# Software-pipelined step order for the interaction and MLP stages, per-table loads of the one-hot ids, and a new Vector and SP issue order

A Trainium2 kernel in raw Bass, reviewed for correctness before it was run.

## The reference

~~~python
import numpy as np
import jax
import jax.numpy as jnp
def _softmax(x, axis=-1):
    return jax.nn.softmax(x, axis=axis)
def _gelu(x):
    return jax.nn.gelu(x, approximate=True)
def _silu(x):
    return jax.nn.silu(x)
def _sigmoid(x):
    return jax.nn.sigmoid(x)
def _layernorm(x, axis=-1, eps=1e-05):
    m = jnp.mean(x, axis=axis, keepdims=True)
    v = jnp.var(x, axis=axis, keepdims=True)
    return (x - m) / jnp.sqrt(v + eps)
def _scatter_add(tgt, idx, src, axis=0):
    return tgt.at[idx].add(src)
def _segment_sum(src, seg, n):
    return jax.ops.segment_sum(src, seg, n)
kernel_name = 'mk_dlrm_tower_d1_rec_r8_d43d44'
def setup_inputs(seed: int=0):
    np.random.seed(seed)
    _w = jnp.asarray
    def _rec_inputs():
        import jax
        import jax.numpy as jnp
        _tk = jax.random.key(seed)
        ids = jnp.stack([jax.random.randint(jax.random.fold_in(_tk, 200 + f), (512,), 0, v, jnp.int32) for f, v in enumerate([12500, 125000, 1000, 1250, 12500, 12500, 1000, 1000, 1000, 1250, 1250, 12500, 12500, 1000, 12500, 1250, 12500, 12500, 12500, 1000, 1000, 1000, 1000, 1000, 1000, 1000])], axis=1)
        tbl_0 = 0.05 * jax.random.normal(jax.random.fold_in(_tk, 500 + 0), (12500, 128), jnp.float32)
        tbl_1 = 0.05 * jax.random.normal(jax.random.fold_in(_tk, 500 + 1), (125000, 128), jnp.float32)
        tbl_2 = 0.05 * jax.random.normal(jax.random.fold_in(_tk, 500 + 2), (1000, 128), jnp.float32)
        tbl_3 = 0.05 * jax.random.normal(jax.random.fold_in(_tk, 500 + 3), (1250, 128), jnp.float32)
        tbl_4 = 0.05 * jax.random.normal(jax.random.fold_in(_tk, 500 + 4), (12500, 128), jnp.float32)
        tbl_5 = 0.05 * jax.random.normal(jax.random.fold_in(_tk, 500 + 5), (12500, 128), jnp.float32)
        tbl_6 = 0.05 * jax.random.normal(jax.random.fold_in(_tk, 500 + 6), (1000, 128), jnp.float32)
        tbl_7 = 0.05 * jax.random.normal(jax.random.fold_in(_tk, 500 + 7), (1000, 128), jnp.float32)
        tbl_8 = 0.05 * jax.random.normal(jax.random.fold_in(_tk, 500 + 8), (1000, 128), jnp.float32)
        tbl_9 = 0.05 * jax.random.normal(jax.random.fold_in(_tk, 500 + 9), (1250, 128), jnp.float32)
        tbl_10 = 0.05 * jax.random.normal(jax.random.fold_in(_tk, 500 + 10), (1250, 128), jnp.float32)
        tbl_11 = 0.05 * jax.random.normal(jax.random.fold_in(_tk, 500 + 11), (12500, 128), jnp.float32)
        tbl_12 = 0.05 * jax.random.normal(jax.random.fold_in(_tk, 500 + 12), (12500, 128), jnp.float32)
        tbl_13 = 0.05 * jax.random.normal(jax.random.fold_in(_tk, 500 + 13), (1000, 128), jnp.float32)
        tbl_14 = 0.05 * jax.random.normal(jax.random.fold_in(_tk, 500 + 14), (12500, 128), jnp.float32)
        tbl_15 = 0.05 * jax.random.normal(jax.random.fold_in(_tk, 500 + 15), (1250, 128), jnp.float32)
        tbl_16 = 0.05 * jax.random.normal(jax.random.fold_in(_tk, 500 + 16), (12500, 128), jnp.float32)
        tbl_17 = 0.05 * jax.random.normal(jax.random.fold_in(_tk, 500 + 17), (12500, 128), jnp.float32)
        tbl_18 = 0.05 * jax.random.normal(jax.random.fold_in(_tk, 500 + 18), (12500, 128), jnp.float32)
        tbl_19 = 0.05 * jax.random.normal(jax.random.fold_in(_tk, 500 + 19), (1000, 128), jnp.float32)
        tbl_20 = 0.05 * jax.random.normal(jax.random.fold_in(_tk, 500 + 20), (1000, 128), jnp.float32)
        tbl_21 = 0.05 * jax.random.normal(jax.random.fold_in(_tk, 500 + 21), (1000, 128), jnp.float32)
        tbl_22 = 0.05 * jax.random.normal(jax.random.fold_in(_tk, 500 + 22), (1000, 128), jnp.float32)
        tbl_23 = 0.05 * jax.random.normal(jax.random.fold_in(_tk, 500 + 23), (1000, 128), jnp.float32)
        tbl_24 = 0.05 * jax.random.normal(jax.random.fold_in(_tk, 500 + 24), (1000, 128), jnp.float32)
        tbl_25 = 0.05 * jax.random.normal(jax.random.fold_in(_tk, 500 + 25), (1000, 128), jnp.float32)
        _rk = jax.random.fold_in(_tk, 7)
        r_bottom_output = -0.000520686 + 1.00062 * jax.random.normal(jax.random.fold_in(_rk, 101), (512, 128), jnp.float32)
        W_top1 = 0.0456912 * jax.random.normal(jax.random.fold_in(_tk, 801), (479, 512), jnp.float32)
        W_top2 = 0.0441942 * jax.random.normal(jax.random.fold_in(_tk, 802), (512, 256), jnp.float32)
        W_top3 = 0.0625 * jax.random.normal(jax.random.fold_in(_tk, 803), (256, 1), jnp.float32)
        b_top1 = jnp.zeros((512,), jnp.float32)
        b_top2 = jnp.zeros((256,), jnp.float32)
        return (r_bottom_output, ids, tbl_0, tbl_1, tbl_2, tbl_3, tbl_4, tbl_5, tbl_6, tbl_7, tbl_8, tbl_9, tbl_10, tbl_11, tbl_12, tbl_13, tbl_14, tbl_15, tbl_16, tbl_17, tbl_18, tbl_19, tbl_20, tbl_21, tbl_22, tbl_23, tbl_24, tbl_25, W_top1, b_top1, W_top2, b_top2, W_top3)
    r_bottom_output, ids, tbl_0, tbl_1, tbl_2, tbl_3, tbl_4, tbl_5, tbl_6, tbl_7, tbl_8, tbl_9, tbl_10, tbl_11, tbl_12, tbl_13, tbl_14, tbl_15, tbl_16, tbl_17, tbl_18, tbl_19, tbl_20, tbl_21, tbl_22, tbl_23, tbl_24, tbl_25, W_top1, b_top1, W_top2, b_top2, W_top3 = _rec_inputs()
    def _L0_rec_setup():
        import jax, jax.numpy as jnp
        import numpy as np
        NUM_FEATURES = 27
        _TRIU_I, _TRIU_J = np.triu_indices(NUM_FEATURES, k=1)
        key = jax.random.key(seed)
        k1, k2 = jax.random.split(key)
        bottom_output = jax.random.normal(k1, (2048, 128), dtype=jnp.float32)
        embeddings = jax.random.normal(k2, (2048, 26, 128), dtype=jnp.float32)
        return {'bottom_output': bottom_output, 'embeddings': embeddings}
    _L0_rec_all = _L0_rec_setup()
    _L0_rec_in = {k: v for k, v in _L0_rec_all.items() if k in ()}
    del _L0_rec_all
    return {'r_bottom_output': r_bottom_output, 'ids': ids, 'tbl_0': tbl_0, 'tbl_1': tbl_1, 'tbl_2': tbl_2, 'tbl_3': tbl_3, 'tbl_4': tbl_4, 'tbl_5': tbl_5, 'tbl_6': tbl_6, 'tbl_7': tbl_7, 'tbl_8': tbl_8, 'tbl_9': tbl_9, 'tbl_10': tbl_10, 'tbl_11': tbl_11, 'tbl_12': tbl_12, 'tbl_13': tbl_13, 'tbl_14': tbl_14, 'tbl_15': tbl_15, 'tbl_16': tbl_16, 'tbl_17': tbl_17, 'tbl_18': tbl_18, 'tbl_19': tbl_19, 'tbl_20': tbl_20, 'tbl_21': tbl_21, 'tbl_22': tbl_22, 'tbl_23': tbl_23, 'tbl_24': tbl_24, 'tbl_25': tbl_25, 'W_top1': W_top1, 'b_top1': b_top1, 'W_top2': W_top2, 'b_top2': b_top2, 'W_top3': W_top3}
def reference(r_bottom_output, ids, tbl_0, tbl_1, tbl_2, tbl_3, tbl_4, tbl_5, tbl_6, tbl_7, tbl_8, tbl_9, tbl_10, tbl_11, tbl_12, tbl_13, tbl_14, tbl_15, tbl_16, tbl_17, tbl_18, tbl_19, tbl_20, tbl_21, tbl_22, tbl_23, tbl_24, tbl_25, W_top1, b_top1, W_top2, b_top2, W_top3):
    import jax
    import jax.numpy as jnp
    def _L0_rec_ref(bottom_output, embeddings):
        import jax, jax.numpy as jnp
        import numpy as np
        NUM_FEATURES = 27
        _TRIU_I, _TRIU_J = np.triu_indices(NUM_FEATURES, k=1)
        all_emb = jnp.concatenate([bottom_output[:, None, :], embeddings], axis=1)
        gram = jnp.einsum('bfd,bgd->bfg', all_emb, all_emb)
        return gram[:, _TRIU_I, _TRIU_J]
    e = jnp.stack([tbl_0[ids[:, 0]], tbl_1[ids[:, 1]], tbl_2[ids[:, 2]], tbl_3[ids[:, 3]], tbl_4[ids[:, 4]], tbl_5[ids[:, 5]], tbl_6[ids[:, 6]], tbl_7[ids[:, 7]], tbl_8[ids[:, 8]], tbl_9[ids[:, 9]], tbl_10[ids[:, 10]], tbl_11[ids[:, 11]], tbl_12[ids[:, 12]], tbl_13[ids[:, 13]], tbl_14[ids[:, 14]], tbl_15[ids[:, 15]], tbl_16[ids[:, 16]], tbl_17[ids[:, 17]], tbl_18[ids[:, 18]], tbl_19[ids[:, 19]], tbl_20[ids[:, 20]], tbl_21[ids[:, 21]], tbl_22[ids[:, 22]], tbl_23[ids[:, 23]], tbl_24[ids[:, 24]], tbl_25[ids[:, 25]]], axis=1)
    z = _L0_rec_ref(r_bottom_output, e)
    z = z.reshape(z.shape[0], -1)
    h = jnp.concatenate([z, r_bottom_output], axis=1)
    h = jnp.maximum(h @ W_top1 + b_top1, 0.0)
    h = jnp.maximum(h @ W_top2 + b_top2, 0.0)
    y = h @ W_top3
    return y
_drawn_inputs = setup_inputs
def setup_inputs(seed=0):
    import zlib
    import numpy as np
    out = dict(_drawn_inputs(seed))
    spreads = {'b_top1': (0.0, 0.1), 'b_top2': (0.0, 0.1)}
    factors = {}
    for name, (base, spread) in spreads.items():
        noise = np.random.default_rng([zlib.crc32(name.encode()), seed]).standard_normal(out[name].shape)
        drawn = base * np.exp(spread * noise) if base else spread * noise
        out[name] = jnp.asarray(drawn.astype(out[name].dtype))
    for name, factor in factors.items():
        out[name] = (out[name] * factor).astype(out[name].dtype)
    return out
~~~

## The kernel before

This version passed the check below.

~~~python
from contextlib import ExitStack
import concourse.bass as bass
from concourse import mybir
F32 = mybir.dt.float32
F32R = mybir.dt.float32r
I32 = mybir.dt.int32
ALU = mybir.AluOpType
ACT = mybir.ActivationFunctionType
P = 128
B = 512
D = 128
TILES = B // P
LAST = TILES - 1
VOCAB = [12500, 125000, 1000, 1250, 12500, 12500, 1000, 1000, 1000, 1250, 1250, 12500, 12500, 1000, 12500, 1250, 12500,
         12500, 12500, 1000, 1000, 1000, 1000, 1000, 1000, 1000]
NTAB = len(VOCAB)
NF = NTAB + 1
PAIRS = NF * (NF - 1) // 2
CHUNKS = 8
TROWS = 1000
TP = TROWS // CHUNKS
ONEHOT = 6
ONEHOT_TABLES = [f for f in range(NTAB) if VOCAB[f] == TROWS][:ONEHOT]
GATHER_TABLES = [f for f in range(NTAB) if f not in ONEHOT_TABLES]
SLOT_TABLE = [None] + ONEHOT_TABLES + GATHER_TABLES
GATHERED = len(GATHER_TABLES)
FIRST_GATHERED = 1 + ONEHOT
QUADS = (GATHERED + 3) // 4
SLOT = 32
PACK = P // SLOT
HALF = 64
NMM = HALF // PACK
COLS = NF - 1
KG = (COLS + 3) // 4
H1, H2 = 512, 256
N1, N2 = H1 // P, H2 // P
LATE_QUADS = 1
EARLY_COLS = FIRST_GATHERED + 4 * (QUADS - LATE_QUADS) - 1
LATE_COLS = COLS - EARLY_COLS
EARLY_KG = EARLY_COLS // 4
def quad_slots(q):
    first = FIRST_GATHERED + 4 * q
    return range(first, min(first + 4, NF))
def plan():
    steps = [("bottom", 0, 0)]
    for i in range(max(ONEHOT, QUADS)):
        if i < ONEHOT:
            steps.append(("onehot", 0, i))
        if i < QUADS:
            steps.append(("quad", 0, i))
    for t in range(1, TILES):
        prev = [("gram", t - 1, 0), ("gram", t - 1, 1), ("layer1", t - 1, 0), ("layer2", t - 1, 0), ("layer3", t - 1, 0)]
        for q in range(QUADS):
            if t == LAST and q == QUADS - 1:
                steps += prev
                prev = []
                steps.append(("gram", LAST, 0))
            elif prev:
                steps.append(prev.pop(0))
            steps.append(("quad", t, q))
        steps += prev
    return steps + [("gram", LAST, 1), ("late_gram", LAST, 0), ("early_layer1", LAST, 0), ("late_layer1", LAST, 0),
                    ("late_layer2", LAST, 0), ("late_layer3", LAST, 0)]
STEPS = plan()
TURNS = [s for s in STEPS if s[0] in ("bottom", "onehot", "quad", "late_gram")]
def turn(step, t, i):
    return TURNS.index((step, t, i))
def last_turn(t):
    return max(n for n, (step, u, q) in enumerate(TURNS)
               if u == t and step != "late_gram" and not (t == LAST and q >= QUADS - LATE_QUADS))
def build(nc, bottom, ids, ids_onehot, tables, w1_pairs, w1_bottom, b1, w2, b2, w3, out):
    ctx = ExitStack()
    with ctx:
        def sb(name, shape, dt=F32):
            return ctx.enter_context(nc.sbuf_tensor(name, shape, dt))
        def ps(name, shape, dt=F32):
            return ctx.enter_context(nc.psum_tensor(name, shape, dt))
        def sem(name):
            return ctx.enter_context(nc.semaphore(name))
        idx = sb("idx", [P, TILES, NTAB], I32)
        idb = sb("idb", [TP, ONEHOT, B], I32)
        rowid = sb("rowid", [TP, CHUNKS])
        raw = sb("raw", [TP, 2, CHUNKS, D])
        hi = sb("hi", [TP, 2, CHUNKS, D], F32R)
        lo = sb("lo", [TP, 2, CHUNKS, D], F32R)
        pick = sb("pick", [TP, CHUNKS, B], F32R)
        bot = sb("bot", [P, TILES, D])
        emb = sb("emb", [P, 2, GATHERED, D])
        embT = sb("embT", [P, B, SLOT])
        pairs = sb("pairs", [P, KG, B])
        w1p = sb("w1p", [P, KG, H1])
        w1b = sb("w1b", [P, H1])
        w2s = sb("w2s", [P, N1, H2])
        w3s = sb("w3s", [P, N2])
        b1s = sb("b1s", [P, N1])
        b2s = sb("b2s", [P, N2])
        h1 = sb("h1", [P, 2, N1, P])
        h2 = sb("h2", [P, 2, N2, P])
        y = sb("y", [1, B])
        ident = sb("ident", [P, P])
        turn_ps = ps("turn_ps", [P, 2, 4, P])
        gram_ps = ps("gram_ps", [P, NMM, P])
        h1_ps = ps("h1_ps", [P, N1, P])
        h2_ps = ps("h2_ps", [P, 4, P])
        s_idx = sem("s_idx")
        s_idb = sem("s_idb")
        s_bottom = sem("s_bottom")
        s_raw = [sem(f"s_raw_{b}") for b in range(2)]
        s_w1 = sem("s_w1")
        s_w2 = sem("s_w2")
        s_gather = [[sem(f"s_gather_{t}_{q}") for q in range(QUADS)] for t in range(TILES)]
        s_ident0 = sem("s_ident0")
        s_ident = sem("s_ident")
        s_rowid = sem("s_rowid")
        s_pad = sem("s_pad")
        s_hi = sem("s_hi")
        s_lo = sem("s_lo")
        s_pick = sem("s_pick")
        s_picked = sem("s_picked")
        s_turn = sem("s_turn")
        s_turnD = sem("s_turnD")
        s_turnA = sem("s_turnA")
        s_gram = sem("s_gram")
        s_pairD = sem("s_pairD")
        s_pairA = sem("s_pairA")
        s_h1mm = sem("s_h1mm")
        s_h1 = sem("s_h1")
        s_h2mm = sem("s_h2mm")
        s_h2 = sem("s_h2")
        s_ymm = sem("s_ymm")
        s_y = sem("s_y")
        s_last1mm = sem("s_last1mm")
        s_last1D = sem("s_last1D")
        s_last1A = sem("s_last1A")
        s_last2mm = sem("s_last2mm")
        s_last2D = sem("s_last2D")
        s_last2A = sem("s_last2A")
        s_out = sem("s_out")
        block = ctx.enter_context(nc.Block())
        def load_table(eng, k):
            f = ONEHOT_TABLES[k]
            src = tables[f].rearrange("(p c) d -> p c d", c=CHUNKS)
            whole = TP // 16 * 16
            eng.dma_start(raw[0:whole, k % 2], src[0:whole]).then_inc(s_raw[k % 2], 16)
            eng.dma_start(raw[whole:TP, k % 2], src[whole:TP]).then_inc(s_raw[k % 2], 16)
        @block.sync
        def _(sp):
            sp.dma_start(idx[:], ids.rearrange("(t p) f -> p t f", p=P)).then_inc(s_idx, 16)
            load_table(sp, 0)
            sp.dma_start(bot[:], bottom.rearrange("(t p) d -> p t d", p=P)).then_inc(s_bottom, 16)
            load_table(sp, 1)
            for k in range(2, ONEHOT):
                sp.wait_ge(s_lo, k - 1)
                load_table(sp, k)
                if k == 3:
                    sp.dma_start(w1p[:], w1_pairs).then_inc(s_w1, 16)
            sp.dma_start(w1b[:], w1_bottom).then_inc(s_w1, 16)
            sp.dma_start(b1s[:], b1).then_inc(s_w1, 16)
            sp.dma_start(w2s[:], w2.rearrange("(k p) n -> p k n", p=P)).then_inc(s_w2, 16)
            sp.dma_start(b2s[:], b2).then_inc(s_w2, 16)
            sp.dma_start(w3s[:], w3).then_inc(s_w2, 16)
            sp.wait_ge(s_y, TILES)
            sp.dma_start(out.rearrange("b o -> o b"), y[:]).then_inc(s_out, 16)
            sp.wait_ge(s_out, 16)
        @block.gpsimd
        def _(pool):
            nc.gpsimd.memset(ident[:], 0.0).then_inc(s_ident0, 1)
            nc.gpsimd.iota(rowid[:], [[1, CHUNKS]], base=0, channel_multiplier=CHUNKS,
                           allow_small_or_imprecise_dtypes=True).then_inc(s_rowid, 1)
            pool.wait_ge(s_ident0, 1)
            nc.gpsimd.affine_select(out=ident[:], in_=ident[:], compare_op=ALU.not_equal, fill=1.0, base=0,
                                    pattern=[[-1, P]], channel_multiplier=1).then_inc(s_ident, 1)
            pool.wait_ge(s_idx, 16)
            for t in range(TILES):
                for q in range(QUADS):
                    if t >= 2:
                        pool.wait_ge(s_turn, turn("quad", t - 2, q) + 1)
                    for slot in quad_slots(q):
                        f = SLOT_TABLE[slot]
                        pool.indirect_dma_start(
                            emb[:, t % 2, slot - FIRST_GATHERED, :], None, tables[f],
                            bass.IndirectOffsetOnAxis(ap=idx[:, t, f:f + 1], axis=0),
                        ).then_inc(s_gather[t][q], 16)
        def wait_turns(eng, n):
            eng.wait_ge(s_turnD, n // 2 + 1)
            if n:
                eng.wait_ge(s_turnA, (n + 1) // 2)
        @block.tensor
        def _(pe):
            def bank_free(n):
                if n >= 2:
                    pe.wait_ge(s_turnA if n % 2 else s_turnD, n // 2)
            def turn_bottom(n):
                bank_free(n)
                pe.wait_ge(s_ident, 1)
                pe.wait_ge(s_bottom, 16)
                for t in range(TILES):
                    last = nc.tensor.transpose(turn_ps[:, n % 2, t, :], bot[:, t, :], ident[:])
                last.then_inc(s_turn, 1)
            def turn_quad(n, t, q):
                bank_free(n)
                slots = quad_slots(q)
                pe.wait_ge(s_gather[t][q], 16 * len(slots))
                for k, slot in enumerate(slots):
                    last = nc.tensor.transpose(turn_ps[:, n % 2, k, :], emb[:, t % 2, slot - FIRST_GATHERED, :], ident[:])
                last.then_inc(s_turn, 1)
            def onehot(n, k):
                bank_free(n)
                pe.wait_ge(s_hi, k + 1)
                pe.wait_ge(s_lo, k + 1)
                acc = turn_ps[:, n % 2, :, :].rearrange("p t b -> p (t b)")
                for c in range(CHUNKS):
                    pe.wait_ge(s_pick, k * CHUNKS + c + 1)
                    nc.tensor.matmul(acc, hi[:, k % 2, c, :], pick[:, c, :], start=(c == 0), stop=False)
                    last = nc.tensor.matmul(acc, lo[:, k % 2, c, :], pick[:, c, :], start=False, stop=(c == CHUNKS - 1))
                    if c < CHUNKS - 1:
                        last.then_inc(s_picked, 1)
                last.then_inc(s_turn, 1)
            def gram(t, h):
                g = 2 * t + h
                wait_turns(pe, last_turn(t))
                if t == 0:
                    pe.wait_ge(s_pad, 1)
                if g:
                    pe.wait_ge(s_pairD, g)
                    pe.wait_ge(s_pairA, g)
                cols = EARLY_COLS if t == LAST else COLS
                for m in range(NMM):
                    b0 = t * P + h * HALF + m * PACK
                    last = nc.tensor.matmul(gram_ps[:, m, 0:PACK * cols],
                                            embT[:, b0:b0 + PACK, :].rearrange("p b s -> p (b s)"),
                                            embT[:, b0:b0 + PACK, 1:1 + cols], start=True, stop=True)
                last.then_inc(s_gram, 1)
            def late_gram(n):
                bank_free(n)
                wait_turns(pe, turn("quad", LAST, QUADS - 1))
                w = PACK * LATE_COLS
                bank = turn_ps[:, n % 2, :, :].rearrange("p t b -> p (t b)")
                for m in range(P // PACK):
                    b0 = LAST * P + m * PACK
                    last = nc.tensor.matmul(bank[:, m * w:(m + 1) * w],
                                            embT[:, b0:b0 + PACK, :].rearrange("p b s -> p (b s)"),
                                            embT[:, b0:b0 + PACK, 1 + EARLY_COLS:NF], start=True, stop=True)
                last.then_inc(s_turn, 1)
            def layer1_part(acc, t, n, first, end):
                bs = slice(t * P, (t + 1) * P)
                ns = slice(n * P, (n + 1) * P)
                for g in range(first, end):
                    rows = P if g < 0 else min(4, COLS - 4 * g) * SLOT
                    last = nc.tensor.matmul(acc, w1b[:, ns] if g < 0 else w1p[0:rows, g, ns],
                                            embT[:, bs, 0] if g < 0 else pairs[0:rows, g, bs],
                                            start=(g < 0), stop=(g == KG - 1))
                return last
            def layer1(t):
                if t == 0:
                    pe.wait_ge(s_w1, 48)
                pe.wait_ge(s_pairD, 2 * t + 2)
                pe.wait_ge(s_pairA, 2 * t + 2)
                if t:
                    pe.wait_ge(s_h1, N1 * t)
                for n in range(N1):
                    last = layer1_part(h1_ps[:, n, :], t, n, -1, KG)
                last.then_inc(s_h1mm, 1)
            def layer2(t):
                if t == 0:
                    pe.wait_ge(s_w2, 48)
                pe.wait_ge(s_h1, N1 * (t + 1))
                if t:
                    pe.wait_ge(s_h2, N2 * t)
                    pe.wait_ge(s_y, t)
                for n in range(N2):
                    for k in range(N1):
                        last = nc.tensor.matmul(h2_ps[:, n, :], w2s[:, k, n * P:(n + 1) * P], h1[:, t % 2, k, :],
                                                start=(k == 0), stop=(k == N1 - 1))
                last.then_inc(s_h2mm, 1)
            def layer3(t):
                pe.wait_ge(s_h2, N2 * (t + 1))
                for k in range(N2):
                    last = nc.tensor.matmul(h2_ps[0:1, N2, :], w3s[:, k:k + 1], h2[:, t % 2, k, :],
                                            start=(k == 0), stop=(k == N2 - 1))
                last.then_inc(s_ymm, 1)
            last1 = [gram_ps[:, 4 * n, :] for n in range(N1)]
            last2 = [h2_ps[:, 0, :], h1_ps[:, 0, :]]
            for step, t, i in STEPS:
                if step == "bottom":
                    turn_bottom(turn(step, t, i))
                if step == "onehot":
                    onehot(turn(step, t, i), i)
                if step == "quad":
                    turn_quad(turn(step, t, i), t, i)
                if step == "gram":
                    gram(t, i)
                if step == "layer1":
                    layer1(t)
                if step == "layer2":
                    layer2(t)
                if step == "layer3":
                    layer3(t)
                if step == "late_gram":
                    late_gram(turn(step, t, i))
                if step == "early_layer1":
                    pe.wait_ge(s_pairD, 2 * TILES)
                    pe.wait_ge(s_pairA, 2 * TILES)
                    for n in range(N1):
                        layer1_part(last1[n], t, n, -1, EARLY_KG)
                if step == "late_layer1":
                    pe.wait_ge(s_pairD, 2 * TILES + 1)
                    pe.wait_ge(s_pairA, 2 * TILES + 1)
                    for n in range(N1):
                        layer1_part(last1[n], t, n, EARLY_KG, KG).then_inc(s_last1mm, 1)
                if step == "late_layer2":
                    pe.wait_ge(s_h2, N2 * LAST)
                    pe.wait_ge(s_y, LAST)
                    for k in range(N1):
                        pe.wait_ge(s_last1A if k % 2 else s_last1D, k // 2 + 1)
                        for n in range(N2):
                            last = nc.tensor.matmul(last2[n], w2s[:, k, n * P:(n + 1) * P], h1[:, t % 2, k, :],
                                                    start=(k == 0), stop=(k == N1 - 1))
                            if k == N1 - 1:
                                last.then_inc(s_last2mm, 1)
                if step == "late_layer3":
                    for k in range(N2):
                        pe.wait_ge(s_last2A if k % 2 else s_last2D, 1)
                        last = nc.tensor.matmul(gram_ps[0:1, 0, :], w3s[:, k:k + 1], h2[:, t % 2, k, :],
                                                start=(k == 0), stop=(k == N2 - 1))
                    last.then_inc(s_ymm, 1)
        def move_turned(copy, n, step, t, i, done):
            if step == "bottom":
                src, dst = turn_ps[:, n % 2, :, :].rearrange("p t b -> p (t b)"), embT[:, :, 0]
            elif step == "onehot":
                src, dst = turn_ps[:, n % 2, :, :].rearrange("p t b -> p (t b)"), embT[:, :, 1 + i]
            else:
                slots = quad_slots(i)
                src = turn_ps[:, n % 2, 0:len(slots), :]
                dst = embT[:, t * P:(t + 1) * P, slots[0]:slots[-1] + 1].rearrange("p b s -> p s b")
            copy(dst, src).then_inc(done, 1)
        def move_pairs(copy, products, b0, nb, samples, first_col, end_col, done):
            cols = end_col - first_col
            for s in samples:
                for r in range(4):
                    own = [c for c in range(first_col, end_col) if c % 4 == r]
                    if not own:
                        continue
                    at = s * cols + own[0] - first_col
                    src = products[s * SLOT:(s + 1) * SLOT, :, at:at + 4 * (len(own) - 1) + 1:4]
                    dst = pairs[r * SLOT:(r + 1) * SLOT, own[0] // 4:own[0] // 4 + len(own), b0 + s:b0 + nb:PACK]
                    last = copy(dst.rearrange("p g m -> p m g"), src)
            last.then_inc(done, 1)
        def move_gram(copy, t, h, samples, done):
            cols = EARLY_COLS if t == LAST else COLS
            move_pairs(copy, gram_ps[:, :, 0:PACK * cols], t * P + h * HALF, HALF, samples, 0, cols, done)
        def move_late(copy, n, samples, done):
            w = PACK * LATE_COLS
            bank = turn_ps[:, n % 2, :, :].rearrange("p t b -> p (t b)")[:, 0:w * (P // PACK)]
            move_pairs(copy, bank.rearrange("p (m w) -> p m w", w=w), LAST * P, P, samples, EARLY_COLS, COLS, done)
        @block.vector
        def _(dve):
            def prepare(k):
                for c in range(CHUNKS):
                    if k:
                        if c < CHUNKS - 1:
                            dve.wait_ge(s_picked, (k - 1) * (CHUNKS - 1) + c + 1)
                        else:
                            dve.wait_ge(s_turn, turn("onehot", 0, k - 1) + 1)
                    nc.vector.tensor_scalar(pick[:, c, :], idb[:, k, :], rowid[:, c:c + 1], None,
                                            ALU.is_equal).then_inc(s_pick, 1)
            def low_parts(k):
                dve.wait_ge(s_hi, k + 1)
                nc.vector.tensor_tensor(lo[:, k % 2], raw[:, k % 2], hi[:, k % 2], ALU.subtract).then_inc(s_lo, 1)
            dve.wait_ge(s_rowid, 1)
            dve.wait_ge(s_idb, 16)
            prepare(0)
            low_parts(0)
            for step, t, i in STEPS:
                if step == "onehot" and i + 1 < ONEHOT:
                    prepare(i + 1)
                    low_parts(i + 1)
                if step == "onehot" and i == 0:
                    nc.vector.memset(embT[:, :, NF:SLOT], 0.0)
                    nc.vector.memset(embT[:, LAST * P:B, 1 + EARLY_COLS:NF], 0.0).then_inc(s_pad, 1)
                if step in ("bottom", "onehot", "quad"):
                    n = turn(step, t, i)
                    if n % 2 == 0:
                        dve.wait_ge(s_turn, n + 1)
                        if step == "quad" and t == LAST and i >= QUADS - LATE_QUADS:
                            dve.wait_ge(s_pad, 1)
                            dve.wait_ge(s_gram, 2 * TILES)
                        move_turned(nc.vector.tensor_copy, n, step, t, i, s_turnD)
                if step == "gram":
                    dve.wait_ge(s_gram, 2 * t + i + 1)
                    move_gram(nc.vector.tensor_copy, t, i, (0, 1), s_pairD)
                if step == "late_gram":
                    n = turn(step, t, i)
                    dve.wait_ge(s_turn, n + 1)
                    move_late(nc.vector.tensor_copy, n, (0, 1), s_pairD)
                if step == "late_layer1":
                    for n in range(0, N1, 2):
                        dve.wait_ge(s_last1mm, n + 1)
                        nc.vector.tensor_scalar(h1[:, t % 2, n, :], gram_ps[:, 4 * n, :], b1s[:, n:n + 1], 0.0,
                                                ALU.add, ALU.max).then_inc(s_last1D, 1)
                if step == "late_layer2":
                    dve.wait_ge(s_last2mm, 1)
                    nc.vector.tensor_scalar(h2[:, t % 2, 0, :], h2_ps[:, 0, :], b2s[:, 0:1], 0.0,
                                            ALU.add, ALU.max).then_inc(s_last2D, 1)
                if step == "late_layer3":
                    dve.wait_ge(s_ymm, TILES)
                    nc.vector.tensor_copy(y[:, t * P:(t + 1) * P], gram_ps[0:1, 0, :]).then_inc(s_y, 1)
        @block.scalar
        def _(act):
            act.dma_start(idb[:].rearrange("p k b -> p (k b)"),
                          ids_onehot.rearrange("k b -> (k b)").partition_broadcast(TP)).then_inc(s_idb, 16)
            def high_parts(k):
                if k >= 2:
                    act.wait_ge(s_turn, turn("onehot", 0, k - 2) + 1)
                act.wait_ge(s_raw[k % 2], 32 * (k // 2 + 1))
                nc.scalar.copy(hi[:, k % 2], raw[:, k % 2]).then_inc(s_hi, 1)
            high_parts(0)
            for step, t, i in STEPS:
                if step == "onehot" and i + 1 < ONEHOT:
                    high_parts(i + 1)
                if step in ("bottom", "onehot", "quad"):
                    n = turn(step, t, i)
                    if n % 2:
                        act.wait_ge(s_turn, n + 1)
                        if step == "quad" and t == LAST and i >= QUADS - LATE_QUADS:
                            act.wait_ge(s_pad, 1)
                            act.wait_ge(s_gram, 2 * TILES)
                        move_turned(nc.scalar.copy, n, step, t, i, s_turnA)
                if step == "gram":
                    act.wait_ge(s_gram, 2 * t + i + 1)
                    move_gram(nc.scalar.copy, t, i, (2, 3), s_pairA)
                if step == "late_gram":
                    n = turn(step, t, i)
                    act.wait_ge(s_turn, n + 1)
                    move_late(nc.scalar.copy, n, (2, 3), s_pairA)
                if step == "layer1":
                    act.wait_ge(s_h1mm, t + 1)
                    for n in range(N1):
                        nc.scalar.activation(h1[:, t % 2, n, :], h1_ps[:, n, :], ACT.Relu,
                                             bias=b1s[:, n:n + 1]).then_inc(s_h1, 1)
                if step == "layer2":
                    act.wait_ge(s_h2mm, t + 1)
                    for n in range(N2):
                        nc.scalar.activation(h2[:, t % 2, n, :], h2_ps[:, n, :], ACT.Relu,
                                             bias=b2s[:, n:n + 1]).then_inc(s_h2, 1)
                if step == "layer3":
                    act.wait_ge(s_ymm, t + 1)
                    nc.scalar.copy(y[:, t * P:(t + 1) * P], h2_ps[0:1, N2, :]).then_inc(s_y, 1)
                if step == "late_layer1":
                    for n in range(1, N1, 2):
                        act.wait_ge(s_last1mm, n + 1)
                        nc.scalar.activation(h1[:, t % 2, n, :], gram_ps[:, 4 * n, :], ACT.Relu,
                                             bias=b1s[:, n:n + 1]).then_inc(s_last1A, 1)
                if step == "late_layer2":
                    act.wait_ge(s_last2mm, 2)
                    nc.scalar.activation(h2[:, t % 2, 1, :], h1_ps[:, 0, :], ACT.Relu,
                                         bias=b2s[:, 1:2]).then_inc(s_last2A, 1)
def kernel(**inputs):
    import numpy as np
    import concourse.bacc as bacc
    from concourse.bass_utils import run_bass_kernel_spmd
    feature = np.array([0] + [f + 1 for f in SLOT_TABLE[1:]])
    i, j = np.triu_indices(NF, k=1)
    low, high = np.minimum(feature[i], feature[j]), np.maximum(feature[i], feature[j])
    row = low * NF - low * (low + 1) // 2 + high - low - 1
    w1 = np.asarray(inputs["W_top1"])
    w1_pairs = np.zeros((P, KG, H1), w1.dtype)
    w1_pairs[SLOT * ((j - 1) % 4) + i, (j - 1) // 4] = w1[row]
    laid = {
        "bottom": inputs["r_bottom_output"],
        "ids": inputs["ids"],
        "ids_onehot": np.asarray(inputs["ids"])[:, ONEHOT_TABLES].T,
        "w1_pairs": w1_pairs,
        "w1_bottom": w1[PAIRS:],
        "b1": np.asarray(inputs["b_top1"]).reshape(N1, P).T,
        "w2": inputs["W_top2"],
        "b2": np.asarray(inputs["b_top2"]).reshape(N2, P).T,
        "w3": np.asarray(inputs["W_top3"]).reshape(N2, P).T,
    }
    for f in range(NTAB):
        laid[f"tbl_{f}"] = inputs[f"tbl_{f}"]
    nc = bacc.Bacc("TRN2", target_bir_lowering=False, num_devices=1)
    arrays, aps = {}, {}
    for name, a in laid.items():
        a = np.ascontiguousarray(a)
        arrays[f"in_{name}"] = a
        aps[name] = nc.dram_tensor(f"in_{name}", a.shape, mybir.dt.from_np(a.dtype), kind="ExternalInput").ap()
    out = nc.dram_tensor("out_y", (B, 1), F32, kind="ExternalOutput").ap()
    build(nc, aps["bottom"], aps["ids"], aps["ids_onehot"], [aps[f"tbl_{f}"] for f in range(NTAB)], aps["w1_pairs"],
          aps["w1_bottom"], aps["b1"], aps["w2"], aps["b2"], aps["w3"], out)
    r = run_bass_kernel_spmd(nc, [arrays], core_ids=[0])
    return r.results[0]["out_y"]
~~~

## The change

The change delays each batch tile's MLP layers by about one tile, so that layer1, layer2 and layer3 of an older tile fill the Tensor engine between the transposes and Gram matmuls of a newer one. The last full tile's layers are spread through the tail around the final Gram steps. The broadcast load of the one-hot ids is split per table with one semaphore each, so the first comparison can start after one short transfer. The Vector engine computes the low parts of a table before its comparisons, which frees the raw buffer earlier, and the large `w1p` load moves behind the table loads.

~~~diff
--- before.py
+++ after.py
@@ -48,19 +48,18 @@
             steps.append(("onehot", 0, i))
         if i < QUADS:
             steps.append(("quad", 0, i))
     for t in range(1, TILES):
-        prev = [("gram", t - 1, 0), ("gram", t - 1, 1), ("layer1", t - 1, 0), ("layer2", t - 1, 0), ("layer3", t - 1, 0)]
+        between = {0: [("gram", t - 1, 0)], 2: [("gram", t - 1, 1)]}
+        if t >= 2:
+            between.update({1: [("layer1", t - 2, 0)], 3: [("layer2", t - 2, 0)], 4: [("layer3", t - 2, 0)]})
+        if t == LAST:
+            between[4] += [("gram", LAST, 0)]
         for q in range(QUADS):
-            if t == LAST and q == QUADS - 1:
-                steps += prev
-                prev = []
-                steps.append(("gram", LAST, 0))
-            elif prev:
-                steps.append(prev.pop(0))
+            steps += between.get(q, [])
             steps.append(("quad", t, q))
-        steps += prev
-    return steps + [("gram", LAST, 1), ("late_gram", LAST, 0), ("early_layer1", LAST, 0), ("late_layer1", LAST, 0),
+    return steps + [("layer1", LAST - 1, 0), ("gram", LAST, 1), ("layer2", LAST - 1, 0), ("late_gram", LAST, 0),
+                    ("layer3", LAST - 1, 0), ("early_layer1", LAST, 0), ("late_layer1", LAST, 0),
                     ("late_layer2", LAST, 0), ("late_layer3", LAST, 0)]
 STEPS = plan()
 TURNS = [s for s in STEPS if s[0] in ("bottom", "onehot", "quad", "late_gram")]
 def turn(step, t, i):
@@ -102,9 +101,9 @@
         gram_ps = ps("gram_ps", [P, NMM, P])
         h1_ps = ps("h1_ps", [P, N1, P])
         h2_ps = ps("h2_ps", [P, 4, P])
         s_idx = sem("s_idx")
-        s_idb = sem("s_idb")
+        s_idb = [sem(f"s_idb_{k}") for k in range(ONEHOT)]
         s_bottom = sem("s_bottom")
         s_raw = [sem(f"s_raw_{b}") for b in range(2)]
         s_w1 = sem("s_w1")
         s_w2 = sem("s_w2")
@@ -151,10 +150,9 @@
             load_table(sp, 1)
             for k in range(2, ONEHOT):
                 sp.wait_ge(s_lo, k - 1)
                 load_table(sp, k)
-                if k == 3:
-                    sp.dma_start(w1p[:], w1_pairs).then_inc(s_w1, 16)
+            sp.dma_start(w1p[:], w1_pairs).then_inc(s_w1, 16)
             sp.dma_start(w1b[:], w1_bottom).then_inc(s_w1, 16)
             sp.dma_start(b1s[:], b1).then_inc(s_w1, 16)
             sp.dma_start(w2s[:], w2.rearrange("(k p) n -> p k n", p=P)).then_inc(s_w2, 16)
             sp.dma_start(b2s[:], b2).then_inc(s_w2, 16)
@@ -355,8 +353,9 @@
             move_pairs(copy, bank.rearrange("p (m w) -> p m w", w=w), LAST * P, P, samples, EARLY_COLS, COLS, done)
         @block.vector
         def _(dve):
             def prepare(k):
+                dve.wait_ge(s_idb[k], 16)
                 for c in range(CHUNKS):
                     if k:
                         if c < CHUNKS - 1:
                             dve.wait_ge(s_picked, (k - 1) * (CHUNKS - 1) + c + 1)
@@ -367,15 +366,14 @@
             def low_parts(k):
                 dve.wait_ge(s_hi, k + 1)
                 nc.vector.tensor_tensor(lo[:, k % 2], raw[:, k % 2], hi[:, k % 2], ALU.subtract).then_inc(s_lo, 1)
             dve.wait_ge(s_rowid, 1)
-            dve.wait_ge(s_idb, 16)
             prepare(0)
             low_parts(0)
             for step, t, i in STEPS:
                 if step == "onehot" and i + 1 < ONEHOT:
+                    low_parts(i + 1)
                     prepare(i + 1)
-                    low_parts(i + 1)
                 if step == "onehot" and i == 0:
                     nc.vector.memset(embT[:, :, NF:SLOT], 0.0)
                     nc.vector.memset(embT[:, LAST * P:B, 1 + EARLY_COLS:NF], 0.0).then_inc(s_pad, 1)
                 if step in ("bottom", "onehot", "quad"):
@@ -406,10 +404,10 @@
                     dve.wait_ge(s_ymm, TILES)
                     nc.vector.tensor_copy(y[:, t * P:(t + 1) * P], gram_ps[0:1, 0, :]).then_inc(s_y, 1)
         @block.scalar
         def _(act):
-            act.dma_start(idb[:].rearrange("p k b -> p (k b)"),
-                          ids_onehot.rearrange("k b -> (k b)").partition_broadcast(TP)).then_inc(s_idb, 16)
+            for k in range(ONEHOT):
+                act.dma_start(idb[:, k, :], ids_onehot[k].partition_broadcast(TP)).then_inc(s_idb[k], 16)
             def high_parts(k):
                 if k >= 2:
                     act.wait_ge(s_turn, turn("onehot", 0, k - 2) + 1)
                 act.wait_ge(s_raw[k % 2], 32 * (k // 2 + 1))
~~~

## The check

The check is the build for the chip, then a run in the instruction-level simulator with its race detector on. The run must end, and the outputs must be finite and agree with the reference within bounds. The ways it can end:

A. it passes
B. a data race: two accesses to the same memory (SBUF, PSUM or DRAM) that nothing orders, a PSUM bank conflict among them
C. a semaphore race: a wait that different increments can meet, or an increment or clear that is not ordered with a wait and can change what the wait sees
D. deadlock or hang: instructions wait on each other for ever, whether the build finds the cycle, the simulator stops, or the run times out
E. NaN or inf turns up in an output or on the way
F. wrong values: finite, but they differ from the reference by more than the check allows
G. a read of memory that was never written or still holds another tile's data, or an access out of bounds
H. the build refuses the kernel: no space, an operand or instruction that the hardware rules do not allow, or a check of the builder such as low-precision accumulation
I. the chip stops the program with an error

## The review, before the run

Constants: QUADS=5, EARLY_COLS=22, LATE_COLS=4, KG=7, EARLY_KG=5. There are 28 turns. Turn 0 is bottom, one-hots are turns 1,3,…,11, tile-0 quads are 2,4,…,10, later quads are 12–26, and late_gram is 27. The turn order is unchanged, so bank parity, gather waits and `last_turn` (11, 16, 21, 25) keep their values.

**New step list.** Tile 1: gram00, q, q, gram01, q, q, q. Tile 2: gram10, q, L1(0), q, gram11, q, L2(0), q, L3(0), q. Tile 3: gram20, q, L1(1), q, gram21, q, L2(1), q, L3(1), gram30, q. Tail: L1(2), gram31, L2(2), late_gram, L3(2), early, late. Each layer appears once, and the eight grams stay in the order that `2 * t + i + 1` expects.

**Tail deadlock (least trusted place).**
- The Vector move of turn 26 waits for `s_gram` >= 8, so gram31 must not need that move.
- PE runs L1(2) first. It needs pairD/pairA >= 6, met by gram21's moves, and `s_h1` >= 8, met by L1(0) and L1(1).
- gram31 needs turn 25 (13 even and 13 odd moves) and pairs >= 7. Vector moves gram30 before it reaches turn 26.
- L2(2) needs `s_h1` >= 12. Scalar skips even turn 26 and goes straight to L1(2).
- late_gram needs turnD >= 14, which gram31 has released.
- L3(2) needs `s_h2` >= 6. Scalar does L2(2) before its late_gram move. No cycle is left.

**h1 and h2, two slots.** Scalar writes `h1[0]` for tile 2 after waiting on `s_h2mm` >= 1, so L2(0) has read it. At late_layer1, Scalar has waited on `s_h2mm` >= 2. Vector is ordered by `s_last1mm`, which PE raises after L2(1). `h2[0]` is rewritten after `s_ymm` >= 1, and `h2[1]` after `s_last2mm`.

**PSUM.**
- `h1_ps`: L1(t) waits `s_h1` >= 4t.
- `h2_ps`: L2(t) waits `s_h2` >= 2t and `s_y` >= t. late_layer2 reuses both banks after `s_h2` >= 6 and `s_y` >= 3.
- `gram_ps`: each gram waits for both movers to finish the previous one; early_layer1 waits for 8.
- Vector reads partitions 0–63 and Scalar 64–127, so they use different quadrants of a bank.
- No accumulation group is interrupted by another `start` in its bank. Early and late layer1 hold one group in each of four banks.

**pairs, newly concurrent.** L1(0) reads batch columns 0–127 while the gram10 moves may write columns 128–191. The bytes are disjoint. Interleaved but disjoint writes by Vector and Scalar to this tensor already ran concurrently in the passing version.

**low_parts before prepare.** At one-hot step i, `lo[(i+1)%2]` was last read by onehot(i-1), turn 2i-1. Vector has already waited for `s_turn` >= 2i+1 at quad(0,i-1). `s_hi` also implies it, because `high_parts` waits for that turn. For progress, `s_hi` >= i+2 needs table i+1, which SP loads once `s_lo` >= i, already raised a step earlier. onehot(i) needs only the previous step's prepare and low_parts. The `pick` chunks keep their `s_picked`/`s_turn` guard.

**ids loads.** Each `idb[:, k, :]` has one DMA and one semaphore waited at 16. `ids_onehot[k]` is a one-dimensional 512-element view, the rank `partition_broadcast` received before. Destination is [125, 512], int32 on both sides, so the HWDGE path needs no cast. Other slices may be in flight while one is read, but they are disjoint. Semaphores total 59 of the 256 on the core, of which some are reserved.

**w1p.** Still three DMAs on `s_w1`, waited only at 48. SP's preceding waits never depend on layer1.

**Uninitialised reads, numerics.** The `s_pad` memsets and the zeroed late slots are unchanged. Matmul operands and accumulation order are the same.

Chances: A 93%, B 2%, C 1%, D 2%, E 0.3%, F 0.5%, G 0.4%, H 0.7%, I 0.1%.
Forecast: A.

## The result

The version passed the check.

## Which parts matter

Each of these was run through the same check:

- the change without its part at lines 155 to 156 (from `if k == 3:`) of the kernel before: passed the check

## Why

Both the changed version and the variant without its part at lines 155 to 156 passed. With the large `w1p` load at `k == 3`, the other edits still hold. Both places fit the code: Tensor reads `w1p` only after `pe.wait_ge(s_w1, 48)`, which needs all three increments. The other points below come from reading the code; no run isolates them.

**Tail order.** On Tensor the steps run quad turn 26, layer1(2), gram(3,1), layer2(2), late_gram. Vector's move of turn 26 holds at `dve.wait_ge(s_gram, 2 * TILES)`, that is 8, and gram(3,1) supplies the eighth increment. gram(3,1) waits only for turns up to 25 and for seven increments each of `s_pairD` and `s_pairA`. Vector finishes gram(3,0)'s move before reaching turn 26, and Scalar skips that even turn. So gram(3,1) runs, Vector moves turn 26, and late_gram gets `s_turnD` 14. With late_gram ahead of gram(3,1), Tensor would wait for Vector's move while Vector waited for the later gram: a deadlock (not run).

**Two-slot `h1` and `h2`.** Scalar's layer1(2) refills `h1` slot 0, last read by layer2(0). Scalar has already passed `act.wait_ge(s_h2mm, t + 1)` for tile 0, since layer2(0) comes earlier in its own step list. `h2` slot 0 is covered likewise by `act.wait_ge(s_ymm, t + 1)`. The code has no direct wait in layer1 for the old reader, so this cover comes from step order. Placing layer1(2) ahead of layer2(0), with the other steps moved so that nothing deadlocks, would let Scalar overwrite live data (not run).

**`pairs` under new overlap.** layer1(0) now follows gram(1,0), so its reads of batch columns 0 to 127 can overlap moves into columns 128 to 191. `layer1_part` slices one tile with `bs`, and `move_gram` starts `move_pairs` at `t * P + h * HALF`, so the bytes are disjoint. The tile's own moves are ordered by `pe.wait_ge(s_pairD, 2 * t + 2)` and its `s_pairA` twin.

**`low_parts` before `prepare`.** Before the change, the last chunk of `prepare(k)` waited for onehot(k-1) before `low_parts(k)` wrote `lo`. Now `low_parts(k)` can run earlier. It writes `lo[:, k % 2]`, last read by onehot(k-2), and `dve.wait_ge(s_hi, k + 1)` follows Scalar's wait for that same turn. With a single `lo` buffer, the new order could overwrite what onehot(k-1) still reads (not run).

Progress holds too. onehot(k-1) needs nothing from step k-1's new work, because its own picks and low parts were issued before.

**Split ids.** Each table's ids have one DMA and one semaphore, and `dve.wait_ge(s_idb[k], 16)` waits for the full count. One shared semaphore with rising thresholds would be unsafe. The Trainium skill's page "DMA: Bandwidth & Descriptors" says increments of a later transfer can fill the count of an earlier unfinished one (not run here).

**PSUM.** Delaying the layers leaves the bank guards by count: `s_h1` at 4t for `h1_ps`, `s_h2` at 2t and `s_y` at t for `h2_ps`. late_layer2 borrows `h1_ps` only after `s_h2` reaches 6, which already implies Scalar's read of layer1(2).

The evidence does not settle which waits are strictly needed, nor whether the new order is faster, since no times are shown.

## On a chip

The pass leaves speed and real DMA timing open; nothing shown measures either on a chip. Vector and Scalar read the Gram banks at the same time in different quadrants, which the Trainium skill's page "PSUM — Partial Sum Buffer" reports as clean on trn2, but this kernel itself was not run there.

## The review in hindsight

The forecast was right. The step that decided it was walking the tail in each engine's own order: "The Vector move of turn 26 waits for `s_gram` >= 8, so gram31 must not need that move", followed by the counts that show gram31 needs only turn 25 and seven pair increments.

The check of `h1` and `h2` also went to the right place. It found that Scalar's rewrites of slot 0 are protected by waits Scalar had already passed, while Vector's late writes of slot 1 are ordered by their own waits on `s_last1mm` and `s_last2mm`.

The `low_parts` paragraph closed both sides of the swap, the old reader of `lo` and the progress of the loads. One phrase there is loose: `s_lo` >= i is raised by `low_parts(i-1)`, which for i of 2 or more is issued at one-hot step i-2, two steps earlier and not one. This only adds slack and does not touch the conclusion.

The line on `w1p` agrees with the extra run: both positions pass.

## What to carry to other kernels

When steps of a multi-engine kernel are reordered, walk the new list once per engine, and for each wait find the increment that meets it and check that its holder does not sit behind the waiter. Look hardest at buffers guarded only by a wait an engine passed in an earlier step, because reordering can remove that guard without changing any wait line. When one DMA is split into several in flight and each part is waited for separately, give each its own semaphore and wait for its full count.
